# A change to a kernel

A Trainium2 kernel in raw Bass. Each change is traced through the code before it is run; then its result is given, and at the end why.

## The inputs

From the reference program:

~~~python
kernel_name = 'mk_macaron_d2_jaxref_r8_782ae7'
~~~

The reference program's inputs, by name, type and shape:

~~~text
L0_attn_hidden_states: float32 [1, 1024, 256]
L0_attn_Wq: float32 [256, 256]
L0_attn_Wk: float32 [256, 256]
L0_attn_Wv: float32 [256, 256]
L0_attn_Wo: float32 [256, 256]
L0_attn_learnable_bias: float32 [32, 128]
L0_attn_softmax_offset: float32 [32]
L0_ffn_gate_cp: float32 [2033]
L0_ffn_up_cp: float32 [2033]
L0_ffn_down_cp: float32 [2033]
L1_attn_w_q: float32 [256, 2048]
L1_attn_w_kv: float32 [256, 1024]
L1_attn_w_dense: float32 [2048, 256]
L1_ffn_w_gate_up: float32 [2048, 256]
L1_ffn_w_proj: float32 [256, 1024]
~~~

## The kernel

This version passes the check below. Parts that the changes do not touch are left out, as marked.

~~~python
import struct
from contextlib import ExitStack
import numpy as np
import concourse.bass as bass
from concourse import mybir
F32 = mybir.dt.float32
F32R = mybir.dt.float32r
BF16 = mybir.dt.bfloat16
F16 = mybir.dt.float16
U8 = mybir.dt.uint8
U32 = mybir.dt.uint32
ALU = mybir.AluOpType
ACT = mybir.ActivationFunctionType
AX_X = mybir.AxisListType.X
P = 128
S = 1024
D = 256
TB = S // P
KT = D // P
HALF = 512
# ... lines 21 to 27 left out
H0 = 32
D0 = D // H0
BAND = 128
GH = 4
NG = H0 // GH
QK_ROWS = 72
ROWS = 96
STRIP_ROWS = 32
SEQ = 3 * BAND
STRIP = SEQ - STRIP_ROWS
H1 = 16
GR = 4
DH = 128
# ... lines 41 to 46 left out
SEG_ROWS = 32
def spline_grid():
    t = np.linspace(0.0, NCTRL - 1.0, NW, dtype=np.float64)
    i = np.clip(np.floor(t).astype(np.int64), 0, NCTRL - 2)
    first = i[::P]
# ... lines 52 to 58 left out
def shape_constants():
    first, f0, in_next = spline_grid()
# ... lines 61 to 76 left out
    hi = round12(basis)
    lo = round12(basis - hi)
# ... lines 79 to 82 left out
    half = D0 // 2
# ... lines 84 to 93 left out
def control_rows():
    first, _, _ = spline_grid()
    row = np.arange(SEG_ROWS)
# ... lines 97 to 100 left out
def build(nc, a):
    ctx = ExitStack()
    with ctx:
        def sem(name):
            return ctx.enter_context(nc.semaphore(name))
# ... lines 106 to 115 left out
        with ExitStack() as named:
            bank = [named.enter_context(nc.psum_tensor(f"bank{i}", [P, HALF], F32))[:, :] for i in range(8)]
        pair = [ctx.enter_context(nc.psum_tensor(f"pair{i}", [P, 2 * HALF], F32)) for i in range(4)]
        keep = Zone(16512)
        X = keep("X", [P, TB, D], F32)
# ... lines 121 to 127 left out
        flipb = keep("flipb", [ROWS, STRIP_ROWS], BF16)
# ... lines 129 to 145 left out
        assert za.at <= zone_z
# ... lines 147 to 163 left out
        assert z.at <= 229344, z.at
# ... lines 165 to 169 left out
        gcR = z("gcR", [ROWS, 3, NCHUNK], F32R)
        assert z.at <= zone_f
        z = Zone(zone_q)
        btab = z("btab", [ROWS, 2 * P], F32)
        btabR = z("btabR", [ROWS, 2 * P], F32R)
        mask_in = z("mask_in", [P, NCHUNK // 4], U32)
# ... lines 176 to 186 stand in the diff
        zone_kt = z.at
        KT3 = z("KT3", [P, 3, GH, S], BF16)
        QT0 = z("QT0", [P, GH, S], BF16)
        zone_v = z.at
        V32 = z("V32", [P, 2, TB, GH, 32], F32)
        WOA = z("WOA", [P, 2, KT, D], F32R)
        MX = z("MX", [P, NG, TB, GH, 3], F32)
        assert z.at <= zone_f
        V9 = z("V9", [P, TB, H0, D0], F32)
        stripS = z("stripS", [P, GH, HALF], F32)
        stripT = z("stripT", [ROWS, 2, GH, STRIP], BF16)
# ... lines 198 to 202 left out
        offb = z("offb", [P, H0], F32)
# ... lines 204 to 214 left out
        assert z.at <= 229344, z.at
        q_keep = Zone(zone_w)("q_keep", [P, 6, QN], BF16)
        q_dram = nc.dram_tensor("q_dram", (6, P, QN), BF16, kind="Internal").ap()
# ... lines 218 to 227 left out
        WQK = z("WQK", [P, 2, KT, 2, D], F32R)
        WV = z("WV", [P, 2, KT, D], F32R)
        assert z.at <= zone_kt + 6 * GH * S
        rope = Zone(zone_v)("rope", [P, 2, S], F32)
        qk_dram = nc.dram_tensor("qk_dram", (2, 3, D0, H0, S), BF16, kind="Internal").ap()
        def queries(g):
            return QT2[:, g % 3 - 1, :, :] if g % 3 else QT0[:, :, :]
# ... lines 235 to 245 left out
        assert z.at <= 229344, z.at
# ... lines 247 to 249 left out
        for name in ("cst_in ident_in cst pool_cst off_in sp_mask_dn sp_gc sp_gp sp_gh sp_g2 sp_gl sp_gt sp_bt sp_mask sp_a sp_b sp_pred sp_hi sp_lo ln_stats ln_aggr "
                     "ln_veps ln_rstd ln_xn ln_tr ln_hi ln_lo x_new gate up silu h hhi hlo down ot yt sq sqa rs rms_v "
                     "rms_r wa_in wa_hi wa_lo rope_in qk_mm v_mm rt1 rt2 p_hi p_r1 p_mid p_lo p_lo_d pads v9 vst m_tr m_ev s1 s1_max m_ops "
                     "eo s2 seq_in seq_ops seq_out s2_exp pv acc_ev otr on wo_mm den quant_in q_out q_in q_sums q_signs q_abs_ q_ops q_tr q_ev w1_hi "
                     "w1_lo k_mm k_hi k_lo qp qp_hi qp_lo sc sc_mx sc_nm sc_exp tp tp_hi tp_lo pv1 rec_ pn ct_hi ct_lo "
                     "dn dn_acc fin_tr out").split():
            s[name] = sem(name)
        w0_in = [sem(f"w0_in{i}") for i in range(3)]
        xh_in = [sem(f"xh_in{i}") for i in range(2)]
        strip_s = [sem(f"strip_s{i}") for i in range(GH)]
        qk_in = [sem(f"qk_in{i}") for i in range(3)]
        qk_out = [sem(f"qk_out{i}") for i in range(2)]
# ... lines 262 to 267 stand in the diff
        NORM_AFTER = [1, 3, 4, None]
        AT_SUMS, AT_BACK, AT_ADD, AT_STATS, AT_APPLY, AT_TURN = MT + 3, MT + 4, MT + 4, MT + 5, MT + 6, MT + 7
        QUANT_BANKS = [6, 7, 0, 1, 2, 3]
        QUANT_OPS = 8
# ... lines 272 to 274 left out
        PIECES = [(0, slice(0, NCHUNK // 2)), (1, slice(0, NCHUNK // 2)), (0, slice(NCHUNK // 2, NCHUNK)), (1, slice(NCHUNK // 2, NCHUNK)),
                  (2, slice(0, NCHUNK))]
        AHEAD = 4
        CHUNKS_AT = {0: [4, 5], 1: [6, 7], 2: [8], 3: [9], 4: [10], 5: [11]}
        def chunks_in(f, t):
            return CHUNKS_AT.get(t, []) if f == 0 else []
# ... lines 281 to 284 left out
        def chunk_before(j):
            return {4: 2, 5: 3, 6: 4, 7: 5, 8: 6, 9: 8, 10: 9, 11: 10}.get(j)
        def count_chunks(pieces):
            return max(CHUNKS.index(p) for p in pieces) + 1
        PASSES2 = ((0, 0), (0, 1))
        TILES1 = []
        for ib in range(TB):
            j0 = max(0, (ib + 1) * P - HALF)
            TILES1.append((ib, 0, j0, (ib + 1) * P - j0))
# ... lines 294 to 300 stand in the diff
            return at_look1[(g, h, N1 - 1)] + 1
        def tiles2(jb):
            return [(b, max(b * HALF, jb * P), (b + 1) * HALF - max(b * HALF, jb * P)) for b in range(2) if jb * P < (b + 1) * HALF]
        def score_tiles(jb):
            out = []
            for b, i0, ni in reversed(tiles2(jb)):
                out += [(b, i0, ni, (0, 1))] if 2 * ni <= HALF else [(b, i0, ni, (0,)), (b, i0, ni, (1,))]
# ... lines 308 to 331 stand in the diff
        RING += [("o", NG - 1, 0), ("o", NG - 1, 1)]
# ... lines 333 to 342 stand in the diff
                elif kind == "m":
                    eng.wait_ge(s["m_ev"], 2 * n + h + 1)
                else:
                    eng.wait_ge(s["on"], 2 * n + h + 1)
        M_OPS = 6
        UNITS = ((1, 0), (0, 0), (1, 1), (0, 1))
        def unit_pair(u):
            return pair[(2, 3, 0, 1)[u]]
        STEPS = H1 * TB
        RT = []
        ORDER = [7, 0, 6, 1, 5, 2, 4, 3]
        def block_of(n):
            return ORDER[n % TB]
        KV = [(kind, 2 * j + half if kind == "k" else 4 * half + j) for half in range(2) for kind in "kv" for j in range(4)]
        Q_FIRST = 14
        def kv_bank(t):
            return bank[(4 if t < 8 else 0) + t % 4]
        def kv_part(t, part):
            kind, i = KV[t]
            return KH1[:, part, i // 2, HALF * (i % 2):HALF * (i % 2 + 1)] if kind == "k" else VH1[:, part, i, :]
# ... lines 363 to 387 left out
        def count_rt(use):
            return sum(1 for u in RT[:at_rt[use] + 1] if u[0] == use[0])
        def rt_bank(use):
            return bank[(4, 5, 3)[at_rt[use] % 3]]
        def wait_rt_bank(eng, use):
            i = at_rt[use] - 3
            if i >= 0:
                eng.wait_ge(s[{"t": "tp_lo", "q": "qp_lo", "d": "dn_acc"}[RT[i][0]]], count_rt(RT[i]))
        block = ctx.enter_context(nc.Block())
        @block.sync
        def _(sp):
# ... lines 399 to 405 left out
            sp.dma_start(mask_in[:, :], a["c_mask_in"]).then_inc(s["sp_mask"], 16)
            sp.dma_start(cprow[:, 2, :], a["cp"][2]).then_inc(w0_in[2], 16)
            sp.dma_start(X[:, 4:8, :], xv[:, 4:8, :]).then_inc(xh_in[1], 16)
            sp.dma_start(mask_dn[:, :], a["c_mask_dn"]).then_inc(s["sp_mask_dn"], 16)
# ... lines 410 to 437 stand in the diff
                sp.dma_start(dst, parts[:, u, q, :, :]).then_inc(qk_out[half], 16)
            def load_heads(g, cols, done):
                heads = slice(GH * g, GH * (g + 1))
                to_q = queries(g)
                for r in range(3):
                    src = qk_dram[1, :, :, heads, cols].rearrange("a j h t -> (a j) h t")
                    sp.dma_start(KT3[24 * r:24 * (r + 1), g % 3, :, cols], src).then_inc(done, 16)
                    n = D0 * (3 - r)
                    src = qk_dram[0, r:3, :, heads, cols].rearrange("a j h t -> (a j) h t")
                    sp.dma_start(to_q[24 * r:24 * r + n, :, cols], src).then_inc(done, 16)
                    if r:
                        src = qk_dram[0, 0:r, :, heads, cols].rearrange("a j h t -> (a j) h t")
                        sp.dma_start(to_q[24 * r + n:24 * (r + 1), :, cols], src).then_inc(done, 16)
            def load_group(g):
# ... lines 452 to 457 left out
                load_heads(g, slice(0, S), qk_in[g % 3])
            def quant_load(c):
                if c < 4:
                    src = a["w_gu"][4 * P * c:4 * P * (c + 1), :].rearrange("(b p) d -> p b d", p=P)
                    sp.dma_start(q_raw[:, :].rearrange("p (b d) -> p b d", b=4), src).then_inc(s["quant_in"], 16)
# ... lines 463 to 469 left out
                if g == 7:
                    sp.wait_ge(s["q_out"], 16 * 6)
                    sp.dma_start(q_keep[:, :, :], q_dram.rearrange("c p n -> p c n")).then_inc(s["q_in"], 16)
            def maxima_rows(g, half):
# ... lines 474 to 482 stand in the diff
                    for u in (2 * half, 2 * half + 1):
                        sp.wait_ge(s[done], u + 1)
                        write_part(u, q)
                for u, done, n in (((0, "p_lo_d", 1), (1, "p_lo_d", 2)), ((2, "p_lo", 1), (3, "p_lo_d", 3)))[half]:
                    sp.wait_ge(s[done], n)
                    write_part(u, 2)
# ... lines 489 to 499 stand in the diff
                    load_group(g + 2)
                if g + 1 < NG:
                    strips_second(g + 1)
                quant_turns(g)
                for half in range(2):
                    for h in range(2 * half, 2 * half + 2):
                        if g + 2 < NG:
                            strip_first(GH * (g + 2) + h)
# ... lines 508 to 510 left out
                    if g + 1 < NG:
                        maxima_rows(g + 1, half)
            sp.wait_ge(s["x_new"], 2 * TB)
            for c in range(5):
                if c >= 2:
                    sp.wait_ge(s["w1_lo"], c - 1)
                src = [a["w_dense"][0:8 * P, :].rearrange("(e p) n -> p e n", p=P), a["w_dense"][8 * P:16 * P, :].rearrange("(e p) n -> p e n", p=P),
# ... lines 518 to 521 left out
                elif c < 2:
                    dst = dst.rearrange("p (e n) -> p e n", e=8)
                sp.dma_start(dst, src).then_inc(raw_in[c % 2], 16)
# ... lines 525 to 530 left out
        def _(pool):
# ... lines 532 to 636 left out
            for m in range(STEPS):
                pool.wait_ge(s["rec_"], m + 1)
                rows = P1[:, m % 3, 0:P * (block_of(m) + 1)]
# ... lines 640 to 643 left out
        def _(act):
            def copy(out, in_):
                return act.activation(out, in_, ACT.Copy)
            def chunk_high(j):
                m, c = CHUNKS[j]
                act.wait_ge(s["sp_pred"], j + 1)
                copy(W0[:, m, 0, HALF * c:HALF * (c + 1)], bank[chunk_banks(j)[0]]).then_inc(s["sp_hi"], 1)
# ... lines 651 to 657 left out
            def coefficients_third(i):
                m, cols = PIECES[i]
                copy(gcR[2 * SEG_ROWS:ROWS, m, cols], cprow[:, m, cols]).then_inc(s["sp_g2"], 1)
            def transposed(i, halves=(0, 1)):
                for b in range(2 * halves[0], 2 * halves[-1] + 2):
                    act.wait_ge(s["ln_tr"], 4 * i + b + 1)
                    copy(lnH[:, b % 2, HALF * (b // 2):HALF * (b // 2 + 1)], bank[b]).then_inc(s["ln_hi"], 1)
            def finish(f, tc):
                act.wait_ge(s["down"], 2 * MT * f + MT * (tc + 1))
                for hh in range(2):
                    copy(OT[:, hh, HALF * tc:HALF * (tc + 1)], bank[2 * tc + hh]).then_inc(s["ot"], 1)
            def ffn(f, side=None):
                base, g = 2 * MT * f, f - 2
                n = NORM_AFTER[f]
                for t in range(2 * MT + 1):
                    if t < 2 * MT:
# ... lines 674 to 676 left out
                        act.activation(sil[:, t % 2, :], bank[4 + t % 2], ACT.Silu).then_inc(s["silu"], 1)
# ... lines 678 to 697 left out
            def attention_weights(i):
                if i == 0:
                    act.wait_ge(s["wa_in"], 16)
                src = wa_raw[:, :, D * i:D * (i + 1)]
                if i < 2:
                    src = src.rearrange("p k (h j) -> p k j h", h=H0)
                    dst = WQK[:, 0, :, i, :].rearrange("p k (j h) -> p k j h", h=H0)
                    act.activation(dst, src, ACT.Copy, scale=(D0 ** -0.5, 1.0)[i]).then_inc(s["wa_hi"], 1)
                else:
                    copy((WV, WOA)[i - 2][:, 0, :, :], src).then_inc(s["wa_hi"], 1)
            def qkv():
                act.wait_ge(s["seq_out"], 16)
                for half in range(2):
                    if half == 0:
                        transposed(TR_OF_SUB[1], (1,))
                    for u in (2 * half, 2 * half + 1):
                        act.wait_ge(s["rt2"], 2 * u + 2)
                        copy(parts[:, u, 0, :, :], rt[:, u, :, :]).then_inc(s["p_hi"], 1)
# ... lines 716 to 722 stand in the diff
                act.wait_ge(s["m_tr"], 2 * g + half + 1)
                if g:
                    act.wait_ge(m_in[half], 32 * g)
                copy(MT3[:, half, :], ring_bank(("m", g, half)).bitcast(BF16)[0:3 * GH // 2, :]).then_inc(s["m_ev"], 1)
                act.wait_ge(s["m_ops"], M_OPS * (2 * g + half + 1))
                if g >= 2:
                    act.wait_ge(s["den"], 4 * (g - 2) + 3)
                heads = slice(2 * half, 2 * half + 2)
                act.activation(EO[:, g % 2, :, heads], mt[2][:, :, heads], ACT.Exp).then_inc(s["eo"], 1)
            def attention():
                for half in range(2):
                    maxima(0, half)
                for g in range(NG):
                    for st in range(2 * TB):
                        jb, h0 = st // 2, 2 * (st % 2)
                        for k, (b, i0, ni, hs) in enumerate(score_tiles(jb)):
                            i2 = at_s2(g, jb, h0, k)
# ... lines 740 to 743 left out
                            src = bank[2 + i2 % 3][:, 0:len(hs) * ni].rearrange("p (h n) -> p h n", h=len(hs))
                            act.activation(PT[:, jb % 2, h0 + hs[0]:h0 + hs[-1] + 1, o:o + ni], src, ACT.Exp).then_inc(s["s2_exp"], 1)
                        if st == 0 and g:
                            outputs(g - 1)
                        use = turn(g, st)
                        if use and use[0] == "m":
                            maxima(use[1], use[2])
                        if st == ABS_STEP and g < 6:
# ... lines 752 to 755 left out
            def outputs(g):
# ... lines 757 to 759 left out
                for b in range(2):
                    copy(oS[:, HALF * b:HALF * (b + 1)], bank[6 + b]).then_inc(s["acc_ev"], 1)
# ... lines 762 to 768 left out
            def quant_out(c):
                act.wait_ge(s["q_tr"], c + 1)
                src = bank[QUANT_BANKS[c]].bitcast(BF16)
                if c < 4:
                    copy(WGU1[:, :, 4 * P * c:4 * P * (c + 1)], src.rearrange("p (k n) -> p k n", k=2)).then_inc(s["q_ev"], 1)
                else:
                    copy(WD1[:, :, P * (c - 4):P * (c - 3)], src.rearrange("p (k n) -> p k n", k=8)).then_inc(s["q_ev"], 1)
# ... lines 776 to 781 left out
            def grouped():
# ... lines 783 to 792 left out
                def scores(n):
                    ib = block_of(n)
# ... lines 795 to 859 left out
        def _(pe):
            def products(out, lhs, rhs, passes, last_kt=KT, first=True, last=True):
                todo = [(k, l, r) for k in range(last_kt) for l, r in passes]
                for i, (k, l, r) in enumerate(todo):
                    ins = pe.matmul(out, lhs(l, k), rhs(r, k), start=first and i == 0, stop=last and i == len(todo) - 1)
# ... lines 865 to 885 left out
            def transposed(th):
                for hh in range(2):
                    for b in range(4):
                        ins = pe.transpose(bank[2 * th + hh][:, P * b:P * (b + 1)], xn[:, 4 * th + b, P * hh:P * (hh + 1)], ident)
# ... lines 890 to 896 left out
            def row_sums(f, tc):
# ... lines 898 to 900 left out
                for tb in range(4 * tc, 4 * tc + 4):
                    ins = pe.matmul(bank[2 * tc][:, tb:tb + 1], sqa[:, P * tb:P * (tb + 1)], ones[:, 0:1], start=True, stop=True)
                ins.then_inc(s["rs"], 1)
            def back(f, tc):
# ... lines 905 to 907 left out
                for b in range(2):
                    for q in range(2):
                        for hh in range(2):
                            tb = 2 * b + q
                            ins = pe.transpose(bank[2 * tc + b][:, D * q + P * hh:D * q + P * (hh + 1)],
                                               OT[:, hh, HALF * tc + P * tb:HALF * tc + P * (tb + 1)], ident)
                    ins.then_inc(s["yt"], 1)
            def ffn(f, side=None):
# ... lines 916 to 918 left out
                def gate_up(t):
# ... lines 920 to 924 left out
                    for m, (b, name, freed) in enumerate(((4, "gate", "silu"), (6, "up", "h"))):
# ... lines 926 to 933 left out
                        products(bank[b + t % 2], lhs, lambda p, k: ln(p, k, HALF * tc, HALF), passes).then_inc(s[name], 1)
                def down(t):
# ... lines 936 to 940 left out
                    for hh in range(2):
                        for i, (l, p) in enumerate(passes):
                            w = W0[:, 2, l, D * k + P * hh:D * k + P * (hh + 1)] if f < 2 else WD1[:, k, P * hh:P * (hh + 1)]
                            ins = pe.matmul(bank[2 * tc + hh], w, (hH if p == 0 else hL)[:, r, :],
                                            start=(k == 0 and i == 0), stop=(k == MT - 1 and i == len(passes) - 1))
                    ins.then_inc(s["down"], 1)
# ... lines 947 to 961 left out
            def qkv():
# ... lines 963 to 969 left out
                def project_v(half):
                    pe.wait_ge(s["rt1"], 3 * (half + 1))
                    for tb in range(4 * half, 4 * half + 4):
                        ins = products(bank[4 + tb // 2][:, D * (tb % 2):D * (tb % 2 + 1)], lambda p, k: ln(p, k, P * tb, P),
                                       lambda p, k: WV[:, p, k, :], PASSES3)
                        if tb % 2:
                            ins.then_inc(s["v_mm"], 1)
# ... lines 977 to 986 left out
                    project(u, 1).then_inc(s["qk_mm"], 1)
                project_v(1)
            def look1(i):
# ... lines 990 to 1002 stand in the diff
                if jb == 0 and k == 0:
# ... lines 1004 to 1009 stand in the diff
                if band_of(i0, ni, jb)[0] <= 0:
                    ins.then_inc(s["s2"], 1)
            def look2_band(g, jb, h0, k):
                if jb == 0 and h0 == 0:
                    pe.wait_ge(strip_t[g % 2], 48 * (g // 2 + 1))
                b, i0, ni, hs = score_tiles(jb)[k]
                n, at = band_of(i0, ni, jb)
                if n > 0:
                    for j, h in enumerate(hs):
                        for q in range(4):
                            rows = slice(STRIP_ROWS * q, STRIP_ROWS * (q + 1))
                            first = STRIP_ROWS * (3 - q) + at
                            ins = pe.matmul(bank[2 + at_s2(g, jb, h0, k) % 3][rows, ni * j:ni * j + n], flipb[:, :],
                                            stripT[:, g % 2, h0 + h, first:first + n], start=False, stop=True, skip_group_check=True)
                    ins.then_inc(s["s2"], 1)
            def values(g, jb, half):
                b, i0, ni = [t for t in tiles2(jb) if t[0] == half][0]
                pe.wait_ge(s["s2_exp"], N2 * g + first2[jb + 1])
                if jb == 0:
# ... lines 1029 to 1034 stand in the diff
                                    PT[:, jb % 2, h, o:o + ni], start=(jb == 0), stop=True, skip_group_check=True)
                if half == 1:
                    ins.then_inc(s["pv"], 1)
            def values_at(g, st):
                jb = st // 2 - 1
# ... lines 1040 to 1042 left out
                if g >= 0 and (len(halves) == 2 or st % 2 == 0):
                    values(g, jb, halves[st % 2])
            def outputs(g, w):
                use = ("o", g, w)
                pe.wait_ge(s["acc_ev"], 2 * g + w + 1)
                wait_ring(pe, use)
                for b in range(4):
                    ins = pe.transpose(ring_bank(use)[:, P * b:P * (b + 1)], oS[:, HALF * w + P * b:HALF * w + P * (b + 1)], ident)
                ins.then_inc(s["otr"], 1)
# ... lines 1052 to 1058 stand in the diff
                    ins = pe.transpose(to[0:3 * GH // 2, P * tb:P * (tb + 1)], src, identb[:, :])
                ins.then_inc(s["m_tr"], 1)
            def transposition(use):
# ... lines 1062 to 1072 stand in the diff
                        ahead = look1_at(g, st)
                        n = len(score_tiles(jb))
                        for k in range(n):
                            look2(g, jb, h, k)
# ... lines 1077 to 1083 left out
                        values_at(g, st)
                        for i in ahead[max(1, n - 1):]:
                            look1(i)
                        transposition(turn(g, st))
                values(NG - 1, TB - 1, 1)
                for w in range(2):
                    outputs(NG - 1, w)
            def attention_out():
                pe.wait_ge(s["on"], 2 * NG)
# ... lines 1093 to 1096 left out
                for tb in range(TB):
                    if tb == 4:
                        pe.wait_ge(s["q_ev"], 2)
                    ins = products(bank[4 + tb // 2][:, D * (tb % 2):D * (tb % 2 + 1)], lambda p, k: ln(p, k, P * tb, P),
                                   lambda p, k: WOA[:, p, k, :], PASSES3)
                    if tb % 2:
                        ins.then_inc(s["wo_mm"], 1)
            def quant_turn(first, last):
                if first == 0:
                    pe.wait_ge(s["q_in"], 16)
                    pe.wait_ge(s["acc_ev"], 2 * NG)
                for c in range(first, last):
                    dst = bank[QUANT_BANKS[c]].bitcast(BF16)
                    for b in range(8):
                        src = q_keep[:, c, D * (b % 4) + P * (b // 4):D * (b % 4) + P * (b // 4 + 1)] if c < 4 else q_keep[:, c, P * b:P * (b + 1)]
                        ins = pe.transpose(dst[:, P * b:P * (b + 1)], src, identb[:, :])
                    ins.then_inc(s["q_tr"], 1)
# ... lines 1114 to 1123 left out
            def grouped():
                pe.wait_ge(s["w1_lo"], 5)
                for t in range(16):
                    kind, i = KV[t]
# ... lines 1128 to 1145 left out
                    if kind == "k":
                        ins = products(to, lambda p, k: WKV1[:, p, k, DH * (i // 2):DH * (i // 2 + 1)], lambda p, k: ln(p, k, HALF * (i % 2), HALF), PASSES3)
                    else:
                        ins = products(to, lambda p, k: ln(p, k, P * i, P), lambda p, k: WKV1[:, p, k, GR * DH:2 * GR * DH], PASSES3)
                    ins.then_inc(s["k_mm"], 1)
                pe.wait_ge(s["k_lo"], 16)
                def scores(n):
                    h, ib = n // TB, block_of(n)
# ... lines 1154 to 1158 left out
                    for c in range(1 if ib < 4 else 2):
                        nj = min(HALF, P * (ib + 1) - HALF * c)
                        out = to[:, HALF * c:HALF * c + nj]
                        for i, (l, r) in enumerate(PASSES3):
                            ins = pe.matmul(out, QH1[:, h % 2, l, P * ib:P * (ib + 1)], KH1[:, r, h // (H1 // GR), HALF * c:HALF * c + nj],
                                            start=(i == 0), stop=(i == 2))
                    ins = pe.matmul(to[:, P * ib:P * (ib + 1)], identb[:, :], causalb[:, :], start=False, stop=True, skip_group_check=True)
# ... lines 1166 to 1173 left out
                for n in range(-1, LAST):
# ... lines 1175 to 1181 left out
                    if 0 <= n - T_LAG < STEPS:
                        m = n - T_LAG
                        pe.wait_ge(s["pn"], m + 1)
                        for c in tiles_t(m):
                            use = ("t", m, c)
                            wait_rt_bank(pe, use)
                            for b in range(min(4, block_of(m) + 1 - 4 * c)):
                                ins = pe.transpose(rt_bank(use)[:, P * b:P * (b + 1)], P1[:, m % 3, HALF * c + P * b:HALF * c + P * (b + 1)], ident)
                            ins.then_inc(s["tp"], 1)
                    if 0 <= n - PV_LAG < STEPS:
# ... lines 1192 to 1198 left out
                        for jb in range(nb):
                            for i, (l, r) in enumerate(PASSES3):
                                ins = pe.matmul(to, VH1[:, l, jb, DH * grp:DH * (grp + 1)], PT1[:, m % 3, r, P * jb:P * (jb + 1)],
# ... lines 1202 to 1204 left out
                for b in range(4):
                    for q in range(2):
                        for hh in range(2):
                            tb = 2 * b + q
                            ins = pe.transpose(bank[b][:, D * q + P * hh:D * q + P * (hh + 1)], ACC1[:, hh, P * ORDER.index(tb):P * (ORDER.index(tb) + 1)], ident)
# ... lines 1210 to 1232 left out
        def _(dve):
# ... lines 1234 to 1314 left out
            def ffn(f, side=None):
                base, g = 2 * MT * f, f - 2
                n = NORM_AFTER[f]
                for t in range(2 * MT + 1):
# ... lines 1319 to 1329 left out
                    if t >= 1:
                        u = base + t - 1
                        dve.wait_ge(s["hhi"], u + 1)
                        dve.tensor_tensor(hL[:, u % NHR, :], hf[:, u % 2, :], hH[:, u % NHR, :].bitcast(F32), ALU.subtract).then_inc(s["hlo"], 1)
# ... lines 1334 to 1347 left out
            def attention_weights(i):
                dve.wait_ge(s["wa_hi"], i + 1)
                src = wa_raw[:, :, D * i:D * (i + 1)]
                if i < 2:
                    src = src.rearrange("p k (h j) -> p k j h", h=H0)
                    hi, lo = (WQK[:, p, :, i, :].rearrange("p k (j h) -> p k j h", h=H0) for p in range(2))
                else:
                    hi, lo = ((WV, WOA)[i - 2][:, p, :, :] for p in range(2))
                for k in range(KT):
                    dve.scalar_tensor_tensor(out=lo[:, k], in0=src[:, k], scalar=D0 ** -0.5 if i == 0 else 1.0, in1=hi[:, k].bitcast(F32),
                                             op0=ALU.mult, op1=ALU.subtract).then_inc(s["wa_lo"], 1)
            def qkv():
                dve.wait_ge(s["rope_in"], 16)
                def rotate(u):
# ... lines 1362 to 1365 left out
                    dve.tensor_tensor(rt[:, u, :, :], ab, rope[:, 0, cols].unsqueeze(1).broadcast_to([P, 2, HALF]), ALU.mult).then_inc(s["rt1"], 1)
                    if u:
                        dve.wait_ge(s["rt2"], 2 * u)
                    for b in range(2):
                        dve.tensor_tensor(rs[:, b, :], ab[:, 1 - b, :], rope[:, 1, cols], ALU.mult).then_inc(s["rt1"], 1)
                    dve.wait_ge(s["rt1"], 3 * u + 3)
                    for b in range(2):
                        dve.tensor_tensor(rt[:, u, b, :], rt[:, u, b, :], rs[:, b, :], (ALU.subtract, ALU.add)[b]).then_inc(s["rt2"], 1)
                def rest(u):
                    dve.wait_ge(s["p_hi"], u + 1)
                    dve.tensor_tensor(rt[:, u, :, :], rt[:, u, :, :], parts[:, u, 0, :, :], ALU.subtract).then_inc(s["p_r1"], 1)
                def low(u):
                    dve.wait_ge(s["p_mid"], u + 1)
                    dve.tensor_tensor(parts[:, u, 2, :, :], rt[:, u, :, :], parts[:, u, 1, :, :], ALU.subtract).then_inc(s["p_lo_d"], 1)
# ... lines 1380 to 1394 left out
                dve.wait_ge(s["pool_cst"], 12)
            def maximum(i):
                g, h, k = LOOK1[i]
                ib, slot, j0, nj = TILES1[k]
# ... lines 1399 to 1405 stand in the diff
                else:
# ... lines 1407 to 1412 stand in the diff
                heads = slice(2 * half, 2 * half + 2)
                top, rest, eo = (t[:, :, heads] for t in mt)
                dve.wait_ge(s["s1_max"], head_done(g, 2 * half + 1))
                if n:
                    dve.wait_ge(s["m_ops"], b)
                dve.tensor_reduce(top, MX[:, g, :, heads, :], AX_X, ALU.max, negate=True).then_inc(s["m_ops"], 1)
                dve.wait_ge(s["m_ops"], b + 1)
                if g:
                    dve.wait_ge(s["m_tr"], n - 1)
                    dve.wait_ge(s["eo"], n - 1)
                dve.tensor_copy(M3[:, :, heads, 0], top).then_inc(s["m_ops"], 1)
                dve.wait_ge(s["m_ops"], b + 2)
                dve.tensor_tensor(rest, top, M3[:, :, heads, 0], ALU.subtract).then_inc(s["m_ops"], 1)
                dve.wait_ge(s["m_ops"], b + 3)
                dve.tensor_copy(M3[:, :, heads, 1], rest).then_inc(s["m_ops"], 1)
                dve.wait_ge(s["m_ops"], b + 4)
                dve.tensor_tensor(M3[:, :, heads, 2], rest, M3[:, :, heads, 1], ALU.subtract).then_inc(s["m_ops"], 1)
                off = offb[:, GH * g + 2 * half:GH * g + 2 * half + 2].unsqueeze(1).broadcast_to([P, TB, 2])
                dve.tensor_tensor(eo, top, off, ALU.add).then_inc(s["m_ops"], 1)
            def outputs(g, w):
# ... lines 1433 to 1435 left out
                tok = slice(4 * w, 4 * (w + 1))
                o = ring_bank(("o", g, w)).rearrange("p (b h e) -> p b h e", b=4, h=GH)
                dve.tensor_tensor(DEN[:, tok, :], o[:, :, :, D0], EO[:, g % 2, tok, :], ALU.add).then_inc(s["den"], 1)
                dve.wait_ge(s["den"], 2 * i + 1)
                dve.reciprocal(REC[:, tok, :], DEN[:, tok, :]).then_inc(s["den"], 1)
                dve.wait_ge(s["den"], 2 * i + 2)
# ... lines 1442 to 1448 stand in the diff
                        for i in look1_at(g, st):
                            maximum(i)
                        use = turn(g, st)
                        if use and use[0] == "o":
                            outputs(use[1], use[2])
                        if st == 0 and 1 <= g < 7:
                            group_sums(g - 1)
                for w in range(2):
                    outputs(NG - 1, w)
            def attention_out():
                transposed(2)
                for tb in range(TB):
                    dve.wait_ge(s["wo_mm"], tb // 2 + 1)
                    dve.tensor_tensor(X[:, tb, :], bank[4 + tb // 2][:, D * (tb % 2):D * (tb % 2 + 1)], X[:, tb, :], ALU.add).then_inc(s["x_new"], 1)
            def group_sums(c):
# ... lines 1464 to 1466 left out
                dve.tensor_reduce(q_sum[:, :], q_abs[:, :].rearrange("p (g e) -> p g e", e=QG), AX_X, ALU.add).then_inc(s["q_sums"], 1)
            def layer1_weights(c):
                dve.wait_ge(s["w1_hi"], c + 1)
                dve.tensor_tensor(layer1_part(c, 1), w_raw[:, c % 2, :], layer1_part(c, 0).bitcast(F32), ALU.subtract).then_inc(s["w1_lo"], 1)
            def queries_low(h, c):
                dve.wait_ge(s["qp_hi"], 2 * h + c + 1)
                cols = slice(HALF * c, HALF * (c + 1))
                dve.tensor_tensor(QH1[:, h % 2, 1, cols], rt_bank(("q", h, c)), QH1[:, h % 2, 0, cols], ALU.subtract).then_inc(s["qp_lo"], 1)
            def grouped():
                for t in range(16):
# ... lines 1477 to 1489 left out
                    dve.tensor_tensor(kv_part(t, 1), kv_bank(t), kv_part(t, 0), ALU.subtract).then_inc(s["k_lo"], 1)
                def scores(n):
                    ib = block_of(n)
# ... lines 1493 to 1495 left out
                    dve.tensor_reduce(mx1[:, n % 2:n % 2 + 1], pair[n % 2][:, 0:P * (ib + 1)], AX_X, ALU.max).then_inc(s["sc_mx"], 1)
# ... lines 1497 to 1500 left out
                def accumulate(b, c):
# ... lines 1502 to 1504 left out
                    src = rt_bank(use)
                    if b == 0:
                        dve.tensor_copy(acc, src).then_inc(s["dn_acc"], 1)
                    else:
                        dve.wait_ge(s["dn_acc"], 4 * (b - 1) + c + 1)
                        dve.tensor_tensor(acc, src, acc, ALU.add).then_inc(s["dn_acc"], 1)
                for n in range(-1, LAST):
# ... lines 1512 to 1519 left out
                    if 0 <= n - EV_LAG < STEPS:
                        m = n - EV_LAG
                        for c in tiles_t(m):
# ... lines 1523 to 1525 left out
                            cols = slice(HALF * c, HALF * c + P * nb)
                            dve.tensor_tensor(PT1[:, m % 3, 1, cols], rt_bank(use)[:, 0:P * nb], PT1[:, m % 3, 0, cols], ALU.subtract).then_inc(s["tp_lo"], 1)
# ... lines 1528 to 1530 left out
                    if 0 <= n - CT_LAG < STEPS and (n - CT_LAG) % 4 == 3:
                        q = (n - CT_LAG) // 4
                        dve.wait_ge(s["ct_hi"], q + 1)
                        cols = slice(HALF * (q % 2), HALF * (q % 2 + 1))
                        ct = CT1[q // 2 % 2]
                        dve.tensor_tensor(ct[:, 1, cols], bank[6 + q % 2], ct[:, 0, cols].bitcast(F32), ALU.subtract).then_inc(s["ct_lo"], 1)
                    for b, c in dense_at(n):
                        accumulate(b, c)
                for tb in range(TB):
# ... lines 1540 to 1554 stand in the diff
            products(1)
            spline_basis()
            for i in range(2):
                coefficients(i)
# ... lines 1559 to 1597 left out
def kernel(**inputs):
# ... lines 1599 to 1601 left out
    rows = control_rows()
# ... lines 1603 to 1625 left out
~~~

## The check

Each version is built for the chip and then run in the instruction-level simulator with its race detector on. The run must end, and the outputs must be finite and agree with the reference within bounds. A version can fail by a data race, a semaphore race, a deadlock, NaN or inf, wrong values, a read of memory that it has not written, or a refusal by the build. The simulator fills memory that was never written with NaN and refuses most reads of bytes that still belong to an earlier tile.

## Change 1, to the kernel above

~~~diff
--- before.py
+++ after.py
@@ -176,11 +176,12 @@
         mask_dn = z("mask_dn", [P, NCHUNK // 4], U32)
         assert z.at <= 229344
         flip = z("flip", [ROWS, STRIP_ROWS], F32)
-        seq = z("seq", [H0, SEQ], F32)
-        seq_r = z("seq_r", [H0, SEQ], F32)
-        seqb = z("seqb", [H0, 3, SEQ], BF16)
+        NSEQ, LSEQ = H0 + GH, SEQ - 1
+        seq = z("seq", [NSEQ, SEQ], F32)
+        seq_r = z("seq_r", [NSEQ, SEQ], F32)
+        seqb = z("seqb", [NSEQ, 3, SEQ], BF16)
         assert z.at <= 229344
-        seq_dram = nc.dram_tensor("seq_dram", (3, H0, SEQ), BF16, kind="Internal").ap()
+        seq_dram = nc.dram_tensor("seq_dram", (3, NSEQ, SEQ), BF16, kind="Internal").ap()
         z = Zone(zone_z)
         MT3 = z("MT3", [3 * GH // 2, 2, S], BF16)
         oS = z("oS", [P, S], F32)
@@ -262,6 +263,7 @@
         qk_first = sem("qk_first")
         m_in = [sem(f"m_in{i}") for i in range(2)]
         strip_t = [sem(f"strip_t{i}") for i in range(2)]
+        strip_f = sem("strip_f")
         raw_in = [sem(f"raw_in{i}") for i in range(2)]
         TR_OF_SUB = [0, 1, 3, 4, 5, 6]
         SUB_OF_FFN = [0, 2, 3, 5]
@@ -294,7 +296,8 @@
             for c, j in enumerate(range(0, j0, HALF)):
                 TILES1.append((ib, c + 1, j, min(HALF, j0 - j)))
         N1 = len(TILES1)
-        LOOK1 = [(0, h, k) for lo, hi in ((0, 4), (4, N1)) for h in range(GH) for k in range(lo, hi)]
+        PAIRS = [(h, k) for lo, hi in ((0, 4), (4, N1)) for h in range(0, GH, 2) for k in range(lo, hi)]
+        LOOK1 = [(0, h + i, k) for h, k in PAIRS for i in range(2)]
         LOOK1 += [(g, h, k) for g in range(1, NG) for h in range(GH) for k in range(N1)]
         at_look1 = {t: i for i, t in enumerate(LOOK1)}
         def head_done(g, h):
@@ -308,24 +311,25 @@
             return out
         first2 = [sum(2 * len(score_tiles(j)) for j in range(jb)) for jb in range(TB + 1)]
         N2 = first2[TB]
-        LEAD = 12
-        PER_STEP = [2, 2, 3, 3, 3, 3, 3, 3, 3, 3, 3, 3, 3, 3, 4, 4]
-        assert sum(PER_STEP) == GH * N1
-        FIRST_TURNS = {head_done(0, 1) + 2: ("m", 0, 0), head_done(0, 3) + 3: ("m", 0, 1)}
+        LEAD, LEAD_FIRST = 12, 4
+        PER_STEP = [[4, 4, 4, 4, 4, 4, 4, 4, 3, 3, 3, 3, 3, 3, 3, 3]]
+        PER_STEP += [[2, 2, 3, 3, 3, 3, 3, 3, 3, 3, 3, 3, 3, 3, 4, 4]] * (NG - 1)
+        assert sum(PER_STEP[0]) == GH * N1 + LEAD - LEAD_FIRST and sum(PER_STEP[1]) == GH * N1
+        FIRST_TURNS = {PAIRS.index((0, N1 - 1)) + 2: 0}
         TURNS = {2: ("o", -1, 0), 3: ("o", -1, 1), 7: ("m", 1, 0), 13: ("m", 1, 1)}
         def turn(g, st):
             kind, d, h = TURNS.get(st, (None, -NG, 0))
             return (kind, g + d, h) if 0 <= g + d < NG else None
         def look1_at(g, st):
-            first = GH * N1 * (g + 1) + LEAD + sum(PER_STEP[:st])
-            return [i for i in range(first, first + PER_STEP[st]) if i < len(LOOK1)]
+            first = (GH * N1 * (g + 1) + LEAD if g else GH * N1 + LEAD_FIRST) + sum(PER_STEP[g][:st])
+            return [i for i in range(first, first + PER_STEP[g][st]) if i < len(LOOK1)]
         def band_of(i0, ni, jb):
             return min(2 * P - (i0 - jb * P), ni), i0 - jb * P
         def at_s2(g, jb, h0, k):
             return N2 * g + first2[jb] + len(score_tiles(jb)) * (h0 // 2) + k
         RING = []
-        for i in range(GH * N1 + LEAD):
-            RING += [("s", i, 0)] + ([FIRST_TURNS[i]] if i in FIRST_TURNS else [])
+        for i in range(GH * N1, GH * N1 + LEAD_FIRST):
+            RING += [("s", i, 0)]
         for g in range(NG):
             for st in range(2 * TB):
                 RING += [("s", i, 0) for i in look1_at(g, st)] + ([turn(g, st)] if turn(g, st) else [])
@@ -333,10 +337,14 @@
         at_ring = {u: i for i, u in enumerate(RING)}
         RING_BANKS = (0, 1, 5)
         def ring_bank(use):
+            if use[0:2] == ("m", 0):
+                return bank[6 + use[2]]
             return bank[RING_BANKS[at_ring[use] % 3]]
         def wait_ring(eng, use):
             i = at_ring[use] - 3
-            if i >= 0:
+            if i < 0:
+                eng.wait_ge(s["s1_max"], GH * N1)
+            else:
                 kind, n, h = RING[i]
                 if kind == "s":
                     eng.wait_ge(s["s1_max"], n + 1)
@@ -410,28 +418,33 @@
             sp.dma_start(causal[:, :], a["c_causal"]).then_inc(s["cst_in"], 16)
             bc = a["band_cols"]
             sp.dma_start(flip[:, :], a["c_flip"]).then_inc(s["seq_in"], 16)
-            sp.dma_start(seq[:, 0:2 * P], bc[:, P - 1, :]).then_inc(s["seq_in"], 16)
-            sp.dma_start(seq[:, 2 * P:SEQ], bc[:, 0, P:2 * P]).then_inc(s["seq_in"], 16)
+            for rows, src in ((slice(0, H0), bc), (slice(H0, NSEQ), a["band_rows"][0:GH])):
+                sp.dma_start(seq[rows, 0:2 * P], src[:, P - 1, :]).then_inc(s["seq_in"], 16)
+                sp.dma_start(seq[rows, 2 * P:LSEQ], src[:, 0, P + 1:2 * P]).then_inc(s["seq_in"], 16)
             sp.wait_ge(s["sp_lo"], 12)
             sp.dma_start(wa_raw[:, :, :], a["wqkvo"].rearrange("(k p) n -> p k n", p=P)).then_inc(s["wa_in"], 16)
             sp.dma_start(rope[:, :, :].rearrange("p w t -> p (w t)"), a["c_rope"]).then_inc(s["rope_in"], 16)
             sp.wait_ge(s["seq_ops"], 6)
-            sp.dma_start(seq_dram.rearrange("q h t -> h q t"), seqb[:, :, :]).then_inc(s["seq_out"], 16)
+            sp.dma_start(seq_dram[:, :, 0:LSEQ].rearrange("q h t -> h q t"), seqb[:, :, 0:LSEQ]).then_inc(s["seq_out"], 16)
             sp.wait_ge(s["x_new"], TB)
             off = a["off"]
             sp.dma_start(offb[:, :], bass.AP(off.tensor, off.offset, [[0, P], [1, H0]])).then_inc(s["off_in"], 16)
             def strip_first(v):
-                if v >= GH:
+                if v >= 2 * GH:
                     sp.wait_ge(s["s1_max"], head_done(v // GH - 1, v % GH))
                 sp.dma_start(stripS[:, v % GH, HALF - 2 * P:HALF], a["band_rows"][v]).then_inc(strip_s[v % GH], 16)
             def strips_second(g):
                 if g == 0:
                     sp.wait_ge(s["seq_out"], 16)
+                if g == 1:
+                    sp.wait_ge(s["s1_max"], GH * N1)
                 if g >= 2:
                     sp.wait_ge(s["s2"], N2 * (g - 1))
+                strips(GH * g, g % 2, strip_t[g % 2])
+            def strips(row, buf, done):
                 for q in range(3):
-                    src = bass.AP(seq_dram.tensor, seq_dram.offset + SEQ * (H0 * q + GH * g), [[1, STRIP_ROWS], [SEQ, GH], [1, STRIP]])
-                    sp.dma_start(stripT[STRIP_ROWS * q:STRIP_ROWS * (q + 1), g % 2, :, :], src).then_inc(strip_t[g % 2], 16)
+                    src = bass.AP(seq_dram.tensor, seq_dram.offset + SEQ * (NSEQ * q + row), [[1, STRIP_ROWS], [SEQ, GH], [1, STRIP]])
+                    sp.dma_start(stripT[STRIP_ROWS * q:STRIP_ROWS * (q + 1), buf, :, :], src).then_inc(done, 16)
             def write_part(u, q):
                 side, half = UNITS[u]
                 dst = qk_dram[side, q, :, :, HALF * half:HALF * (half + 1)].rearrange("(b d) h t -> (d h) b t", b=2)
@@ -474,9 +487,10 @@
                 sp.wait_ge(s["m_ev"], 2 * g + half + 1)
                 for i in range(2):
                     sp.dma_start(queries(g)[ROWS:ROWS + 3, 2 * half + i, :], MT3[3 * i:3 * i + 3, half, :]).then_inc(m_in[half], 16)
+            strips_second(0)
+            strips(H0, 1, strip_f)
             for h in range(GH):
-                strip_first(h)
-            strips_second(0)
+                strip_first(GH + h)
             sp.wait_ge(s["pads"], 2)
             for half in range(2):
                 for q, done in enumerate(("p_hi", "p_mid")):
@@ -489,11 +503,7 @@
                 sp.wait_ge(qk_out[half], 16 * 6)
                 load_heads(0, slice(HALF * half, HALF * (half + 1)), (qk_first, qk_in[0])[half])
             load_group(1)
-            for h in range(2):
-                strip_first(GH + h)
             maxima_rows(0, 0)
-            for h in range(2, GH):
-                strip_first(GH + h)
             maxima_rows(0, 1)
             for g in range(NG):
                 if g + 2 < NG:
@@ -716,7 +726,9 @@
                     for u in (2 * half, 2 * half + 1):
                         act.wait_ge(s["p_r1"], u + 1)
                         copy(parts[:, u, 1, :, :], rt[:, u, :, :]).then_inc(s["p_mid"], 1)
-                for i in range(TB // 2):
+                    values_out(half)
+            def values_out(half):
+                for i in range(2 * half, 2 * half + 2):
                     act.wait_ge(s["v_mm"], i + 1)
                     copy(V9[:, 2 * i:2 * i + 2, :, :].rearrange("p t h d -> p (t h d)"), bank[4 + i]).then_inc(s["v9"], 1)
             def maxima(g, half):
@@ -990,13 +1002,38 @@
                 g, h, k = LOOK1[i]
                 ib, _, j0, nj = TILES1[k]
                 use = ("s", i, 0)
-                if i == 0:
-                    pe.wait_ge(qk_first, 16 * 8)
-                elif i == 4 * GH or (g and h == 0 and k == 0):
+                if h == 0 and k == 0:
                     pe.wait_ge(qk_in[g % 3], 16 * 8 * (g // 3 + 1))
                 wait_ring(pe, use)
                 pe.matmul(ring_bank(use)[:, 0:nj], queries(g)[0:ROWS, h, P * ib:P * (ib + 1)], KT3[0:ROWS, g % 3, h, j0:j0 + nj],
                           start=True, stop=True).then_inc(s["s1"], 1)
+            def look1_pair(n):
+                h0, k = PAIRS[n]
+                ib, slot, j0, nj = TILES1[k]
+                if n == 0:
+                    pe.wait_ge(qk_first, 16 * 8)
+                    pe.wait_ge(s["rt1"], 9)
+                elif n == 1:
+                    pe.wait_ge(s["rt1"], 12)
+                elif n == 2:
+                    pe.wait_ge(s["v9"], TB // 4)
+                elif n >= 3:
+                    pe.wait_ge(s["s1_max"], 2 * (n - 2))
+                if n == 2 * 4:
+                    pe.wait_ge(qk_in[0], 16 * 8)
+                for i in range(2):
+                    ins = pe.matmul(pair[n % 3][:, HALF * i:HALF * i + nj], queries(0)[0:ROWS, h0 + i, P * ib:P * (ib + 1)], KT3[0:ROWS, 0, h0 + i, j0:j0 + nj],
+                                    start=True, stop=True, skip_group_check=True)
+                if slot == 0:
+                    if n == 0:
+                        pe.wait_ge(strip_f, 48)
+                    w = min(2 * P, nj)
+                    for i in range(2):
+                        for q in range(4):
+                            first = STRIP_ROWS * (3 - q) + 2 * P - w
+                            ins = pe.matmul(pair[n % 3][STRIP_ROWS * q:STRIP_ROWS * (q + 1), HALF * i + nj - w:HALF * i + nj], flipb[:, :],
+                                            stripT[:, 1, h0 + i, first:first + w], start=False, stop=True, skip_group_check=True)
+                ins.then_inc(s["s1"], 2)
             def look2(g, jb, h0, k):
                 b, i0, ni, hs = score_tiles(jb)[k]
                 i2 = at_s2(g, jb, h0, k)
@@ -1004,6 +1041,8 @@
                     pe.wait_ge(m_in[h0 // 2], 32 * (g + 1))
                 if i2 >= 3:
                     pe.wait_ge(s["s2_exp"], i2 - 2)
+                else:
+                    pe.wait_ge(s["s1_max"], GH * N1)
                 for j, h in enumerate(hs):
                     ins = pe.matmul(bank[2 + i2 % 3][:, ni * j:ni * (j + 1)], KT3[:, g % 3, h0 + h, P * jb:P * (jb + 1)],
                                     queries(g)[:, h0 + h, i0:i0 + ni], start=(j == 0), stop=True, skip_group_check=True)
@@ -1029,6 +1068,8 @@
                     pe.wait_ge(s["vst"], g + 1)
                     if g:
                         pe.wait_ge(s["acc_ev"], 2 * g)
+                    else:
+                        pe.wait_ge(s["m_ev"], 2)
                 for h in range(GH):
                     o = i0 - jb * P
                     ins = pe.matmul(bank[6 + b][32 * h:32 * (h + 1), i0 - HALF * b:i0 - HALF * b + ni], V32[:, g % 2, jb, h, :],
@@ -1052,7 +1093,10 @@
             def maxima(g, half):
                 use = ("m", g, half)
                 pe.wait_ge(s["m_ops"], M_OPS * (2 * g + half) + M_OPS - 1)
-                wait_ring(pe, use)
+                if g:
+                    wait_ring(pe, use)
+                else:
+                    pe.wait_ge(s["v9"], TB // 2)
                 to = ring_bank(use).bitcast(BF16)
                 for tb in range(TB):
                     src = M3[:, tb, 2 * half:2 * half + 2, :].rearrange("p h q -> p (h q)")
@@ -1062,11 +1106,13 @@
                 if use:
                     (outputs if use[0] == "o" else maxima)(use[1], use[2])
             def attention():
-                pe.wait_ge(s["v9"], TB // 2)
-                pe.wait_ge(s["rt1"], 12)
-                for i in range(GH * N1 + LEAD):
+                for n in range(len(PAIRS)):
+                    look1_pair(n)
+                    if n in FIRST_TURNS:
+                        maxima(0, FIRST_TURNS[n])
+                for i in range(GH * N1, GH * N1 + LEAD_FIRST):
                     look1(i)
-                    transposition(FIRST_TURNS.get(i))
+                maxima(0, 1)
                 for g in range(NG):
                     for st in range(2 * TB):
                         jb, h = st // 2, 2 * (st % 2)
@@ -1399,7 +1445,7 @@
                 out = ring_bank(("s", i, 0))[:, 0:nj]
                 mx = MX[:, g, ib, h, slot:slot + 1]
                 if k == 0:
-                    dve.wait_ge(strip_s[h], 16 * (g + 1))
+                    dve.wait_ge(strip_s[h], 16 * g)
                 dve.wait_ge(s["s1"], i + 1)
                 if slot == 0:
                     dve.tensor_tensor_reduce(out, out, stripS[:, h, HALF - nj:HALF], 1.0, LOWEST, ALU.add, ALU.max, mx).then_inc(s["s1_max"], 1)
@@ -1407,6 +1453,14 @@
                     dve.tensor_reduce(mx, out, AX_X, ALU.max).then_inc(s["s1_max"], 1)
                 if k == N1 - 1 and h % 2:
                     maxima(g, h // 2)
+            def maximum_pair(n):
+                h0, k = PAIRS[n]
+                ib, slot, j0, nj = TILES1[k]
+                dve.wait_ge(s["s1"], 2 * n + 2)
+                src = pair[n % 3][:, :].rearrange("p (h j) -> p h j", h=2)[:, :, 0:nj]
+                dve.tensor_reduce(MX[:, 0, ib, h0:h0 + 2, slot], src, AX_X, ALU.max).then_inc(s["s1_max"], 2)
+                if k == N1 - 1:
+                    maxima(0, h0 // 2)
             def maxima(g, half):
                 n = 2 * g + half
                 b = M_OPS * n
@@ -1442,7 +1496,9 @@
                 dst = xn[:, tok, GH * D0 * g:GH * D0 * (g + 1)].rearrange("p b (h e) -> p b h e", h=GH)
                 dve.tensor_tensor(dst, o[:, :, :, 0:D0], REC[:, tok, :].unsqueeze(3).broadcast_to([P, 4, GH, D0]), ALU.mult).then_inc(s["on"], 1)
             def attention():
-                for i in range(GH * N1 + LEAD):
+                for n in range(len(PAIRS)):
+                    maximum_pair(n)
+                for i in range(GH * N1, GH * N1 + LEAD_FIRST):
                     maximum(i)
                 for g in range(NG):
                     for st in range(2 * TB):
@@ -1540,15 +1596,15 @@
                     dve.wait_ge(s["fin_tr"], tb // 2 + 1)
                     dve.tensor_tensor(X[:, tb, :], bank[tb // 2][:, D * (tb % 2):D * (tb % 2 + 1)], X[:, tb, :], ALU.add).then_inc(s["x_new"], 1)
             def sequences():
-                dve.wait_ge(s["seq_in"], 48)
+                dve.wait_ge(s["seq_in"], 80)
                 dve.tensor_copy(flipb[:, :], flip[:, :]).then_inc(s["seq_ops"], 1)
-                dve.tensor_copy(seqb[:, 0, :], seq[:, :]).then_inc(s["seq_ops"], 1)
+                dve.tensor_copy(seqb[:, 0, 0:LSEQ], seq[:, 0:LSEQ]).then_inc(s["seq_ops"], 1)
                 dve.wait_ge(s["seq_ops"], 2)
-                dve.tensor_tensor(seq_r[:, :], seq[:, :], seqb[:, 0, :], ALU.subtract).then_inc(s["seq_ops"], 1)
+                dve.tensor_tensor(seq_r[:, 0:LSEQ], seq[:, 0:LSEQ], seqb[:, 0, 0:LSEQ], ALU.subtract).then_inc(s["seq_ops"], 1)
                 dve.wait_ge(s["seq_ops"], 3)
-                dve.tensor_copy(seqb[:, 1, :], seq_r[:, :]).then_inc(s["seq_ops"], 1)
+                dve.tensor_copy(seqb[:, 1, 0:LSEQ], seq_r[:, 0:LSEQ]).then_inc(s["seq_ops"], 1)
                 dve.wait_ge(s["seq_ops"], 4)
-                dve.tensor_tensor(seqb[:, 2, :], seq_r[:, :], seqb[:, 1, :], ALU.subtract).then_inc(s["seq_ops"], 2)
+                dve.tensor_tensor(seqb[:, 2, 0:LSEQ], seq_r[:, 0:LSEQ], seqb[:, 1, 0:LSEQ], ALU.subtract).then_inc(s["seq_ops"], 2)
             norm_stats(0, 0)
             products(0)
             norm_apply(0, 0)
~~~

### Trace

1. The hunks in order.
   - `seq`, `seq_r` and `seqb` grow from 32 to 36 partitions, and `seq_dram` to 36 rows; `LSEQ` = 383.
   - New semaphore `strip_f`.
   - Group 0 of `LOOK1` is reordered into head pairs.
   - `LEAD_FIRST` = 4, `PER_STEP` becomes per group, and `RING` starts at look 48.
   - `ring_bank` for `("m", 0, half)` becomes bank 6+half, and `wait_ring` gets a wait for its first three uses.
   - SP: five `seq_in` loads, strip loads moved, `strips` split out, stripT buffer 1 filled early under `strip_f`.
   - ACT: the V9 copies are split by half.
   - PE: `look1_pair`, first waits in `look2` and `values`, and `maxima(0, .)` waits on `v9`.
   - DVE: `strip_s` count, `maximum_pair`, `sequences` widths.

2. Sequence loads. `seq_in` gets flip plus 2 × 2 loads, 5 × 16 = 80, and DVE waits for 80. Columns 0..255 and 256..382 (127 wide, matching `P + 1:2 * P`) are written in rows 0..31 and 32..35. Every DVE operation uses `0:LSEQ`, starts at partition 0 and covers 36 partitions. Is column 383 read? The strip access reads offset s + y, at most 31 + 351 = 382, and the store writes 0..382 of each row. The row base `SEQ * (NSEQ * q + row)` peaks at row 107 for row 32, and its four heads reach row 35 of part q. Column 383 is never read. Row partitions are the only growth, so bytes per partition are unchanged.

3. Does moving the source from column P to P + 1 change the bias? The flip maps strip row s to output row 31 - s, so output (r, c) takes seq[127 - r + c]. Row 127 gives seq[c], and row 0 gives seq[127 + c], so seq[256] belongs to column 129. The new source is the consistent one for a band that depends on c - r. The old one repeated column 128 there and passed, so the far `band_cols` values evidently tolerate it. For `band_rows` the diagonal next to the mask is handled exactly. The host construction of these arrays is left out.

4. Loop counts. Query blocks 0..3 have one tile and 4..7 two, so N1 = 12. `PAIRS` has 24 entries: 0-3 and 4-7 for k < 4, then 8-15 and 16-23. `PER_STEP[0]` sums to 32 + 24 = 56 = 48 + 12 - 4. Group 0 covers 52..107 and group 1 starts at 96 + 12 = 108, with no gap. `head_done(0, 1)` is 32, met after pair 15 (2 × 16); `head_done(0, 3)` is 48.

5. PSUM of the pairs. `pair[n % 3]` covers banks 0/1, 2/3, 4/5. `unit_pair` gives u=2 pair 0 and u=3 pair 1, and each unit makes three `rt1` increments.
   - n=0 waits 9 and n=1 waits 12, after the DVE reads of those units.
   - n=2 needs banks 4 and 5, which held V products for tb 0..3. The wait `v9 >= 2` follows the ACT copies i=0,1.
   - n >= 3 waits `2 * (n - 2)`, which is the count after pair n - 3: n=3 gives 2, n=12 gives 20, n=23 gives 42.

   No bank is reused before its reader is done.

6. Accumulation within a pair. Each head's matmul starts its own bank with `start=True`, nj ≤ 512. The strip matmuls then use `start=False` on columns whose bits were just set in all four quadrants, so they add, as the Trainium skill's PSUM page states. For ib=0, w = 128 and first = 32(3 - q) + 128, ending at most at 352, the strip width. This selects band columns 128..255, as `stripS[:, h, HALF - nj:HALF]` did. For nj = 512 the last 256 columns get the band. The first pair waits `strip_f >= 48`, three DMAs. `flipb` precedes it through `seq_ops`, `seq_out` and the strips.

7. `maximum_pair` waits `2n + 2`; PE increments by 2 on its last matmul. Matmuls complete in program order by the TensorE page, so both heads are in. The reduce reads a [P, 2, nj] view over two banks and writes [P, 2] of `MX`. It is one PSUM input into SBUF, legal for the vector engine. No DVE step needs stripS for group 0.

8. Can stripT buffer 1 be overwritten too early? `strips_second(1)` waits `s1_max >= 48`, which follows the last strip product. `strip_t[1]` still gets 48 per use, since the early fill counts on `strip_f`. StripS: v = 4..7 is now the first write and needs no reader; v = 8 waits `head_done(1, 0)`. DVE waits 16 × g, so 16 for group 1 and 32 for group 2: the counts agree.

9. Ring. Looks 48, 49, 50 have positions 0..2 and wait `s1_max >= 48`, freeing banks 0, 1, 5. Look 51 waits `s1_max >= 49`. In `look2`, i2 = 0..2 uses banks 2, 3, 4 after the same 48. Step order in `RING`, looks then turn, equals the PE order; with ahead of four and n=4, the tail `ahead[3:]` issues the fourth. The interleaving of the first entries is in lines left out, but the tail slice fixes the split.

10. First maxima. FIRST_TURNS is {17: 0}. PE needs `m_ops >= 5`, which DVE delivers after pair 15 with no wait on later PE work. Half 1 follows look 51; DVE runs its maxima after pair 23, before `maximum(48)`, so there is no cycle. Banks 6 and 7 held V products until `v9 >= 4`, which PE waits for. `values` at jb=0 waits `m_ev >= 2` before overwriting them. For group 1, DVE needs `m_tr >= 1` and 2, and these precede step 0. Its looks 71 and 95 fall in steps 4 and 11, before turns 7 and 13.

11. Earlier V9 copies. ACT in half 0 now waits for `v_mm` 1 and 2, which come from `project_v(0)` waiting on `rt1 >= 3`; the printed lines give that no dependence on ACT's second half. Could V9 or stripT buffer 1 overlie a temporary still live in qkv? `rope` lies on V32 only: both are 8192 bytes at `zone_v`. WQK and WV end by `zone_kt` + 24576, below V9. The placement of `rt`, `rs` and `parts`, and the pool's wait before V32, stand in lines left out. `v9 = 4` still follows `p_r1 = 4`, hence all rotations.

12. SP order: both strips after `seq_out`, then the stripS loads, then pads, parts, group 0, group 1 and the maxima rows. None waits on a later SP transfer. The `qk_in[0]` wait of 128 at n=8 equals its eight DMAs, and `qk_first` is the same.

13. Weighing. Counts, banks and strip indices close. The riskiest new access is the pair write into banks 4 and 5 at n=2, closed by `pe.wait_ge(s["v9"], TB // 4)`. What remains is unprinted aliasing of V9 and stripT buffer 1 and the host's band arrays. The forecast is a pass.

Verdict before the run: it passes the check (chance of passing: 77 in 100).

### Result

The version passed the check. It also gave the right result on a Trainium2 chip.

## Why change 1 passed

A near version read memory that it had not written, or went out of bounds:

~~~text
RuntimeError: Attempt to read data for psum tensor pair0 (id: 9) accessed memory that's potentially conflicting with
  - bank0 (line 117, 
~~~

From that version to this one:

~~~diff
--- before.py
+++ after.py
@@ -727,5 +727,7 @@
                         act.wait_ge(s["p_r1"], u + 1)
                         copy(parts[:, u, 1, :, :], rt[:, u, :, :]).then_inc(s["p_mid"], 1)
-                for i in range(TB // 2):
+                    values_out(half)
+            def values_out(half):
+                for i in range(2 * half, 2 * half + 2):
                     act.wait_ge(s["v_mm"], i + 1)
                     copy(V9[:, 2 * i:2 * i + 2, :, :].rearrange("p t h d -> p (t h d)"), bank[4 + i]).then_inc(s["v9"], 1)
@@ -1021,5 +1023,5 @@
                     pe.wait_ge(qk_in[0], 16 * 8)
                 for i in range(2):
-                    ins = pe.matmul(bank[2 * (n % 3) + i][:, 0:nj], queries(0)[0:ROWS, h0 + i, P * ib:P * (ib + 1)], KT3[0:ROWS, 0, h0 + i, j0:j0 + nj],
+                    ins = pe.matmul(pair[n % 3][:, HALF * i:HALF * i + nj], queries(0)[0:ROWS, h0 + i, P * ib:P * (ib + 1)], KT3[0:ROWS, 0, h0 + i, j0:j0 + nj],
                                     start=True, stop=True, skip_group_check=True)
                 if slot == 0:
@@ -1030,5 +1032,5 @@
                         for q in range(4):
                             first = STRIP_ROWS * (3 - q) + 2 * P - w
-                            ins = pe.matmul(bank[2 * (n % 3) + i][STRIP_ROWS * q:STRIP_ROWS * (q + 1), nj - w:nj], flipb[:, :],
+                            ins = pe.matmul(pair[n % 3][STRIP_ROWS * q:STRIP_ROWS * (q + 1), HALF * i + nj - w:HALF * i + nj], flipb[:, :],
                                             stripT[:, 1, h0 + i, first:first + w], start=False, stop=True, skip_group_check=True)
                 ins.then_inc(s["s1"], 2)
~~~

The easiest place to break was the name under which PSUM is written. `bank0` to `bank7` are allocated in a `with` block that closes, and `pair0` to `pair3` are then allocated over the same storage, so both names reach the same bytes. The simulator refuses a read through one tensor of bytes last written through the other.

`maximum_pair` reads `pair[n % 3][:, :]`. In this version both PE writers use that tensor: the score matmul writes `pair[n % 3][:, HALF * i:HALF * i + nj]`, and the strip matmul writes the last `w` columns of the same range.

The near version wrote `bank[2 * (n % 3) + i]` in both places. Its message names a read of `pair0` conflicting with `bank0`, which matches the first such pair, n = 0. The addresses of these writes were the same, so for them only ownership differed. The diff's other hunk splits the V9 copies by half; those copies read `bank[4 + i]`, so it has no part in the reported conflict between `pair0` and `bank0`. The message and the stated check give this rule; no skill page does.

Later looks write and read through `ring_bank`, a `bank` name on both sides. Bank reuse holds by `rt1` 9 and 12, `v9` 2, then `s1_max` at `2 * (n - 2)`. The version passed the simulator and gave the right result on a chip. The near version has no chip run shown.

The trace in hindsight. The forecast was right, by steps 5 to 7: banks freed, bits set, both heads complete before the reduce. None of them asked whether writer and reader use the same tensor name. Step 5 says "`pair[n % 3]` covers banks 0/1, 2/3, 4/5" and checks reuse only, so the risk the near version met was not closed expressly.

A false phrase, step 2: "The row base ... peaks at row 107". The base peaks at 36 × 2 + 32 = 104; its fourth head reaches 107. The bound still holds. The same step's "Every DVE operation uses `0:LSEQ`" is too wide: it is true of the `seq`, `seq_r` and `seqb` operations, while the unchanged `flipb` copy covers 96 partitions.

Step 3 rests on left-out host arrays and guesses that the old column was tolerated. Steps 9 and 11 rest on left-out lines. The result settles for this test the doubts over V9, stripT buffer 1 and the band arrays.

To carry over. When a change reads PSUM through a wider tensor laid over the banks, check that the matmuls feeding that read write through the same tensor, besides checking that the banks are free.
